# Convolution, top-key gated low-rank feed-forward and residual, in split float32

A Trainium2 kernel in raw Bass, and a series of changes to it. Each change is traced through the code, then its result is given.

The kernel walks 16 tiles, and SP, Act, PE and DVE each run their own unrolled loop over the same index `i`, with the stages of different tiles overlapped. Act rounds most float32 operands to a high part, DVE subtracts to get most of the low parts, and PE adds up three float32r products; DVE also transposes, picks the top scores, gates and adds to the residual rows, while SP loads and stores. Tiles 0 to 5 and the last two go through direct output products, and tiles 6 to 13 go in pairs through seven products, some of which use sums of blocks of `b_w`, built in the three slots of `b_sums`. Nothing but hand-written semaphores orders the engines: each wait names a count that its producers' increments reach. Slots indexed by `t % 2`, `t % XN` or a fixed number are reused, so every rewrite must be ordered behind the readers of the old contents.

## The inputs

The reference program's inputs, by name, type and shape:

~~~text
x: float32 [32, 64, 1024]
cond_128: float32 [32, 128]
fside_S_0: float32 [64]
L0_cond_weight: float32 [64, 16, 9]
L0_cond_c_weight: float32 [64, 128]
L0_ffn_A_w: float32 [512, 1024]
L0_ffn_B_w: float32 [1024, 512]
L0_ffn_Wq_w: float32 [16, 1024]
L0_ffn_keys: float32 [64, 16]
~~~

## The kernel

This version passes the check below. Parts that the changes do not touch are left out, as marked.

~~~python
from contextlib import ExitStack
import concourse.bass as bass
from concourse import mybir
ALU = mybir.AluOpType
ACT = mybir.ActivationFunctionType
F32 = mybir.dt.float32
F32R = mybir.dt.float32r
P = 128
TAKEN = -float(2**127)
SCALING = 2.0
NT = 16
TW = 5
TS = 4
FP = 6
NP = (NT - 2 - FP) // 2
TB = 4
LD = FP + 2 * NP
NN = 8
NG = 4
TG = NT // NG
NH = NN // 2
CI = 16
R = 8
LB = 128
NM = LB + 1
LK = LB // 2
L = 1024
J = 512
RD = 16
JQ = J + RD
HB = JQ // 2
E = 64
RANK = 8
JC = J // P
D = 128
SMALL_CW, SMALL_C, SMALL_B, SMALL_K, SMALL_KH, SMALL_M = 0, 64, 96, 100, 164, 228
SMALL = 229
def adaln_ffn(nc, x_blocks, x_rows, conv_w, a_wq, b_w, small, out):
    with ExitStack() as ctx:
        def sb(name, shape, dt=F32):
            return ctx.enter_context(nc.sbuf_tensor(name, shape, dt))
        def ps(name, shape):
            return ctx.enter_context(nc.psum_tensor(name, shape, F32))
        def sem(name):
            return ctx.enter_context(nc.semaphore(name))
        XB, XN = 3, 4
        XE, XO = NN * (LK + 1), NN * LK
        XS, XG = XE + XO, NH * NM
        XW = XS + XO
# ... lines 50 to 103 left out
        z_dram = nc.dram_tensor("z_dram", (2, 4, 32, 4, P), F32, kind="Internal").ap()
# ... lines 105 to 187 left out
        s_qtp = sem("s_qtp")
        s_qt = sem("s_qt")
        s_scp = sem("s_scp")
        s_nm = sem("s_nm")
        s_e = sem("s_e")
        s_dve = sem("s_dve")
        s_alone = sem("s_alone")
        s_zg = sem("s_zg")
        s_zt = sem("s_zt")
        s_zo = sem("s_zo")
        s_zi = sem("s_zi")
        s_zthi = sem("s_zthi")
        s_ztlo = sem("s_ztlo")
        s_out = sem("s_out")
        s_added = sem("s_added")
        block = ctx.enter_context(nc.Block())
        STEPS = 7
        A_DVE = (5, 7)
        A_POOL = 6
        A_ACT = tuple(r for r in range(R) if r not in A_DVE and r != A_POOL)
        def a_hi_done(r):
            if r == A_POOL:
                return s_ahp, 1
            return (s_ahd, A_DVE.index(r) + 1) if r in A_DVE else (s_ahi, A_ACT.index(r) + 1)
        def x_split_count(t, half=1):
            return 2 * t + half + 1 if t < 2 else t + 3
        BP = 4
        def w_lo_done(g):
            return (s_wlop, 1) if g == 1 else (s_wlo, max(g, 1))
        def b_lo_done(c):
            return (s_blo, c) if c else (s_blop, BP)
        def x_lo_done(t, half=1):
            return s_xlo, x_split_count(t, half)
# ... lines 221 to 224 left out
        def x_slot(t):
            return x_blk[:, t % 2 * XW:(t % 2 + 1) * XW] if t >= TW else x_blk[:, t % XB * XS:(t % XB + 1) * XS]
        def w_src(g):
            return w_raw[:, g] if g < 2 else w_late[:, g - 2]
        def out_count(t, k):
            return 2 * (t if t < FP else t - 2 * NP) + k + 1
        def zt_first(t):
            return 4 * (t % 2)
        def zt_of(tile):
            return zt_raw[tile % 2].rearrange("j tb c tl -> j c tb tl")
        def zt_half(tile, half):
            return a_raw[:, tile % 2, 0:J].rearrange("j (tb x) -> j tb x", tb=4)[:, :, 64 * half:64 * half + 64]
        def zt_at(zt, first, count):
            return zt[:, first:first + count].rearrange("j b c (tb tl) -> j (b c) tb tl", tb=4)
        def sums_at(s):
            return z_sums[:, s].rearrange("j tb (c tl) -> j c tb tl", c=JC)
        def pair_banks(m):
            if m == NP - 1:
                return p_conv[:, 0, :], p_conv[:, 1, :], p_conv[:, 2, :], p_t[:]
            return p_out[:, 0, :], p_out[:, 1, :], p_conv[:, 2, :], p_t[:]
        def rows_come(t):
            return s_xn[t % XN], 16 * (t // XN + 1)
        def x_part(x, t, half):
            if t == 0:
                return x[:, half * XG:(half + 1) * XG]
            if t == 1:
                return x[:, XE:XS] if half else x[:, 0:XE]
            return x[:, 0:XS] if t < TW else x[:, 0:3 * XO]
        def x_raw(t, half):
            return x_part(x_slot(t) if t < TW else x_slot(t)[:, NN:], t, half)
# ... lines 255 to 262 left out
        def z_bank(t, k):
            return (p_out if t == 1 else p_z)[:, k, :]
        def u_bank(pair):
            return p_z[:, 1 - pair, :]
        def scores_at(t):
            return z_bank(t, 0)[:, HB:HB + (2 if t >= TS else 1) * E]
        def parts(t):
            if t == NT - 1:
# ... lines 271 to 273 left out
        def _(sp):
            def load_blocks(t):
                if t >= TW:
                    last = max(t - 2, TW - 1)
                    sp.wait_ge(s_xhi, x_split_count(last))
                    sp.wait_ge(*x_lo_done(last))
                elif t >= XB:
                    sp.wait_ge(s_xhi, x_split_count(t - XB))
                    sp.wait_ge(*x_lo_done(t - XB))
                sp.dma_start(x_slot(t)[:, 0:XS], x_blocks[t]).then_inc(x_come(t)[0], 16)
            def load_rows(t):
                if t >= XN:
                    sp.wait_ge(s_st[t % XN], 32 * (t // XN))
                else:
                    sp.wait_ge(*b_lo_done(t))
                sp.dma_start(x_nat[:, t % XN, :], x_rows[t]).then_inc(s_xn[t % XN], 16)
            def store(t, k):
                _, lo, hi = parts(t)[k]
                sp.wait_ge(s_added, out_count(t, k))
                sp.dma_start(out[t][:, lo:hi], x_nat[:, t % XN, lo:hi]).then_inc(s_st[t % XN], 16)
            def store_half(m, row, col, s):
                t, cols = FP + 2 * m + row, slice(col * J, (col + 1) * J)
                sp.wait_ge(s, m + 1)
                sp.dma_start(out[t][:, cols], x_nat[:, t % XN, cols]).then_inc(s_st[t % XN], 16)
            def load_b(k, rows, half):
                sp.dma_start(b_sums[(0, 1, 2, 1)[k]], b_w[:, 2 * rows:2 * rows + 2, half * J:(half + 1) * J]).then_inc(s_bt[k], 16)
            sp.dma_start(w_raw[:, 0], conv_w[:, 0]).then_inc(s_w[0], 16)
            for h in range(2):
                sp.dma_start(x_part(x_slot(0), 0, h), x_part(x_blocks[0], 0, h)).then_inc(s_x0[h], 16)
            for h in range(2):
                sp.dma_start(x_part(x_slot(1), 1, h), x_part(x_blocks[1], 1, h)).then_inc(s_x1[h], 16)
            load_blocks(2)
            for r in range(R):
                sp.dma_start(a_raw[:, r, :], a_wq[:, r]).then_inc(s_a[r], 16)
            load_blocks(3)
            sp.dma_start(sm[:, SMALL_KH:SMALL], small[:, SMALL_KH:SMALL]).then_inc(s_keys, 16)
            sp.dma_start(w_raw[:, 1], conv_w[:, 1]).then_inc(s_w[1], 16)
            for c in range(JC):
                sp.dma_start(b_raw[:, c, :], b_w[:, c]).then_inc(s_b[c], 16)
            load_blocks(4)
            def z_out(t):
# ... lines 315 to 320 left out
            def z_in(t):
                sp.wait_ge(s_zo, 64 * (t + 1))
                if 2 <= t < FP + 2:
                    sp.wait_ge(s_ztlo, t - 1)
                elif t >= FP + 2:
                    m = (t - FP - 2) // 2
                    sp.wait_ge(s_zsum, 3 * m + 3)
# ... lines 328 to 337 left out
            load_rows(1)
            load_rows(2)
            load_rows(3)
            z_out(2)
            z_in(2)
            sp.wait_ge(s_alo, R)
            load_b(0, 0, 0)
            load_b(1, 0, 1)
            sp.wait_ge(s_tr, 2 * TW)
            load_b(2, 1, 1)
            for g in range(2, NG):
                sp.dma_start(w_src(g), conv_w[:, g]).then_inc(s_w[g], 16)
            store(0, 0)
            for i in range(3, NT):
                m = (i - FP - 3) // 2
                if i == TB + 3:
                    sp.wait_ge(s_btlo, 3)
                    load_b(3, 1, 0)
                if i <= FP + 1:
                    store(i - 3, 1)
                elif i >= FP + 4 and i % 2 == 0:
                    store_half(m, 0, 0, s_c11)
                elif i >= FP + 5:
                    store_half(m - 1, 1, 0, s_c21)
                if i == NT - 1:
                    load_rows(NT - 2)
                    load_rows(NT - 1)
                z_out(i)
                if i + 4 < NT:
                    load_blocks(i + 4)
                z_in(i)
                if i <= FP + 1:
                    store(i - 2, 0)
                elif i == FP + 2:
                    store(FP - 1, 1)
                elif i % 2 == 0:
                    store_half(m, 0, 1, s_c12)
                    store_half(m, 1, 1, s_c22)
                if i <= FP:
                    load_rows(i + 1)
                elif FP + 3 <= i < NT - 1 and i % 2:
                    load_rows(i - 1)
                    load_rows(i)
            store_half(NP - 1, 0, 0, s_c11)
            store_half(NP - 1, 0, 1, s_c12)
            store_half(NP - 1, 1, 1, s_c22)
            store(NT - 2, 0)
            store_half(NP - 1, 1, 0, s_c21)
            store(NT - 2, 1)
            for k in range(len(parts(NT - 1))):
# ... lines 388 to 405 left out
            def split_w(g):
                pool.wait_ge(s_whi, g + 1)
                nc.gpsimd.tensor_tensor(w_lo[:, g % 2], w_raw[:, g], w_hi[:, g % 2].bitcast(F32), ALU.subtract).then_inc(s_wlop, 1)
# ... lines 409 to 417 left out
        def _(act):
            def high(dst, src, s):
                nc.scalar.activation(dst, src, ACT.Copy).then_inc(s, 1)
            def split_w(g):
                act.wait_ge(s_w[g], 16)
                if g >= 2:
                    act.wait_ge(s_conv, 2 * TG * (g - 1))
                high(w_hi[:, g % 2], w_src(g), s_whi)
            def split_x(t, half=1):
                if t < 2:
                    act.wait_ge((s_x0, s_x1)[t][half], 16)
                else:
                    act.wait_ge(*x_come(t))
                if t >= 2:
                    act.wait_ge(s_conv, 2 * (t - 1))
                if t >= TW:
                    act.wait_ge(s_xd, 2 * (t - TW + 1))
                high(x_part(x_hi[:, t % 2], t, half), x_raw(t, half), s_xhi)
            def sum_w(g):
                act.wait_ge(s_ws, g)
                if g >= 2:
                    act.wait_ge(s_conv, 2 * TG * (g - 1))
                high(ws_hi[:, g % 2], ws_raw[:], s_wshi)
# ... lines 441 to 454 left out
            def add_u_shared(t):
# ... lines 456 to 465 left out
                last.then_inc(s_cu, 1)
            def split_h(t):
                act.wait_ge(s_tr, 2 * (t + 1))
                if t >= 2:
                    act.wait_ge(s_z, t - 1)
                high(h_hi[:, t % 2], h_t[:], s_hhi)
            def split_a(r):
                act.wait_ge(s_a[r], 16)
                high(a_hi[:, r, :], a_raw[:, r, :], s_ahi)
            def split_b(c):
                act.wait_ge(s_b[c], 16)
                high(b_hi[:, c, :], b_raw[:, c, :], s_bhi)
            def split_z(t):
                if t == LD:
                    act.wait_ge(s_p2, NP)
                elif t == LD + 1:
                    act.wait_ge(s_p3, NP)
                elif t >= 2:
                    act.wait_ge(s_out, out_count(t - 2, 1))
                act.wait_ge(s_zi, 16 * (t + 1))
                high(zt_at(zt_hi, zt_first(t), 2), zt_of(t), s_zthi)
            def split_z1(m):
                if m:
                    act.wait_ge(s_p2, m)
                else:
                    act.wait_ge(s_out, out_count(FP - 2, 1))
                act.wait_ge(s_zi, 16 * (FP + 2 * m + 1))
                high(zt_at(zt_hi, 0, 2), zt_of(FP + 2 * m), s_z1hi)
            def split_z12(m):
                if m:
                    act.wait_ge(s_p6, m)
                act.wait_ge(s_zsum, 3 * m + 2)
                high(zt_at(zt_hi, 2, 2), sums_at(1), s_z12hi)
            def split_z34(m):
                if m:
                    act.wait_ge(s_p3, m)
                else:
                    act.wait_ge(s_out, out_count(FP - 1, 1))
                act.wait_ge(s_zsum, 3 * m + 3)
                high(zt_at(zt_hi, 4, 2), sums_at(0), s_z34hi)
            def split_z22(m):
                if m:
                    act.wait_ge(s_p4, m)
                act.wait_ge(s_zi, 16 * (FP + 2 * m + 2))
                high(zt_at(zt_hi, 6, 1), zt_of(FP + 2 * m + 1)[:, 2:4], s_z22hi)
            def split_bt(k):
                act.wait_ge(s_btsum, k + 1)
                high(bt_hi[:, k], b_sums[(0, 0, 1, 0)[k]], s_bthi)
            def copy_xy(m):
                x, y, _, _ = pair_banks(m)
                act.wait_ge(s_p1, m + 1)
                if m == 0:
                    act.wait_ge(s_added, out_count(FP - 1, 1))
                elif m < NP - 1:
                    act.wait_ge(s_c12, m)
                high(y, x, s_xy)
            def copy_yz(m):
                _, y, _, z = pair_banks(m)
                act.wait_ge(s_p6, m + 1)
                if m:
                    act.wait_ge(s_c21, m)
                high(z, y, s_yz)
            def copy_zx(m):
# ... lines 529 to 531 left out
                high(x, z, s_zx)
            def take_q(i):
                act.wait_ge(s_zq, i + 1)
                if i == 0:
                    act.wait_ge(s_qz, 1)
                if 1 <= i < TS:
                    act.wait_ge(s_qtp, i)
                if i > TS:
                    act.wait_ge(s_qd, i - TS)
                query = z_bank(i, 1)[:, J - HB:HB]
                if i < TS:
                    high(q_w[:, 0:RD], query, s_q)
                else:
                    high(q_s[:].rearrange("t (k d) -> t k d", k=2), query.unsqueeze(1).to_broadcast([P, 2, RD]), s_q)
            def copy_q(i):
                act.wait_ge(s_qtp, i + 1)
                high(q_f[:], p_conv[:, 2, 0:P], s_qt)
            def split_q(i):
                act.wait_ge(s_qd, i - TS + 1)
                high(q_hi[:], q_x[:], s_qhi)
            def spread_q(i):
                act.wait_ge(s_qlo, i - TS + 1)
                act.wait_ge(s_scp, i)
                if i == TS:
# ... lines 556 to 564 left out
            def exp(i):
                act.wait_ge(s_nm, i + 1)
                nc.scalar.activation(e_all[:], sc[:], ACT.Exp, bias=neg_max[:]).then_inc(s_e, 1)
# ... lines 568 to 574 left out
            add_u(0, 1)
            split_x(2)
            split_h(0)
            for r in A_ACT:
                split_a(r)
            add_u(1)
            split_x(3)
            add_u(2)
            take_q(0)
            split_h(1)
            copy_q(0)
            add_u(3)
            exp(0)
            split_h(2)
            split_x(4)
            split_keys()
            take_q(1)
            split_w(1)
            copy_q(1)
            split_b(0)
            split_b(1)
            take_q(2)
            exp(1)
            copy_q(2)
            split_h(3)
            split_z(0)
            split_b(2)
            split_b(3)
            add_u(4)
            exp(2)
            sum_w(1)
            split_x(5)
            take_q(3)
            split_z(1)
            split_h(4)
            for i in range(3, NT):
                m = (i - FP - 3) // 2
                if i > 3:
                    take_q(i)
                if i < TS:
                    copy_q(i)
                else:
                    split_q(i)
                    spread_q(i)
                if i + 2 < NT:
                    add_u_shared(i + 2)
                exp(i)
                if i >= FP + 4 and i % 2 == 0:
                    copy_zx(m)
                if FP + 3 <= i < NT - 1 and i % 2:
                    copy_xy(m)
                if i == NT - 2:
                    copy_xy(NP - 1)
                if i <= FP:
                    split_z(i - 1)
                if i == FP + 1:
                    split_z1(0)
                if i >= FP + 2 and i % 2 == 0:
                    split_z12((i - FP - 2) // 2)
                if FP + 3 <= i < NT - 1 and i % 2:
                    split_z34(m)
                    split_z22(m)
                if i + 3 < NT:
                    split_x(i + 3)
                if i in (5, 7):
                    split_w(i // 2)
                    sum_w(i // 2)
                if i + 2 < NT:
                    split_h(i + 2)
                if TB <= i < TB + 4:
                    split_bt(i - TB)
                if FP + 3 <= i < NT - 1 and i % 2:
                    split_z1(m + 1)
                    copy_yz(m)
                if i == NT - 2:
                    split_z34(NP - 1)
                    split_z22(NP - 1)
            copy_yz(NP - 1)
            split_z(NT - 2)
            copy_zx(NP - 1)
            split_z(NT - 1)
        @block.tensor
        def _(pe):
            def direct(t, half, ab, k, first, last):
                w, x = ((w_hi, x_hi), (w_hi, x_lo), (w_lo, x_hi))[k]
                blocks = x[:, t % 2, half * XG:(half + 1) * XG] if t == 0 else x[:, t % 2, 0:XS]
                samples = NH if t == 0 else NN
                even, odd = blocks[:, 0:samples * (LK + 1)], blocks[:, samples * (LK + 1):]
                for s, part in enumerate((odd, even[:, samples:]) if ab else (even[:, 0:samples * LK], odd)):
                    mm = nc.tensor.matmul(conv_rows(t, half)[:, ab, :], w[:, t // TG % 2, s, :], part,
                                          start=first and s == 0, stop=last and s == 1)
                return mm
            def products_u(pair):
# ... lines 668 to 691 left out
            def conv_direct(t, ks):
# ... lines 693 to 700 left out
                for k in ks:
# ... lines 702 to 705 left out
                    for ab in range(2):
                        mm = direct(t, 0, ab, k, k == 0, k == 1)
                        if k == 1:
                            mm.then_inc(s_conv, 1)
            def conv_products(t, dst, ws, part, onto):
                for k, (w, x) in enumerate(((ws[0], x_hi), (ws[1], x_hi), (ws[0], x_lo))):
                    if x is x_lo:
# ... lines 713 to 715 left out
                return mm
            def conv_sum(t):
                g = t // TG
                if t == TW or t % TG == 0:
                    pe.wait_ge(s_wshi, g)
                    pe.wait_ge(s_wslo, g)
                    pe.wait_ge(s_whi, g + 1)
                    pe.wait_ge(*w_lo_done(g))
                pe.wait_ge(s_xhi, x_split_count(t))
                if t == TW:
                    pe.wait_ge(*rows_done(t - 1))
                else:
                    pe.wait_ge(s_tr, 2 * t)
                conv_products(t, p_conv[:, 1, :], (ws_hi[:, g % 2, :], ws_lo[:, g % 2, :]), 1, False).then_inc(s_cs, 1)
# ... lines 730 to 735 left out
            def conv(t):
                conv_direct(t, (0, 2, 1))
            def z_product(t, k, banks, chunks):
                if chunks[0] == 0:
                    if k == 0 and 1 in banks:
                        pe.wait_ge(s_hhi, t + 1)
                        if t == 0:
                            pe.wait_ge(s_u, 2)
                        if t == 1:
                            pe.wait_ge(*rows_done(1))
                        if t == 2:
                            pe.wait_ge(s_zg, 2)
                        if t >= 3:
                            pe.wait_ge(s_zg, 2 * t - 1)
                    if k == 0 and 1 not in banks and t >= 3:
                        pe.wait_ge(s_zg, 2 * t)
                    if k == 1 and 1 in banks:
                        pe.wait_ge(s_hlo, t + 1)
                h, a = ((h_hi, a_hi), (h_lo, a_hi), (h_hi, a_lo))[k]
                for r in chunks:
                    if t == 0 and k == 0:
                        pe.wait_ge(*a_hi_done(r))
                    if t == 0 and k == 2:
                        pe.wait_ge(s_alo, r + 1)
                    for b in banks:
                        mm = nc.tensor.matmul(z_bank(t, b)[:, 0:HB], h[:, t % 2, r, :], a[:, r, b * HB:(b + 1) * HB],
                                              start=k == 0 and r == 0, stop=k == 2 and r == R - 1)
                        if k == 2 and r == R - 1:
                            mm.then_inc(s_zq if b else s_z, 1)
            def turn_q(i):
                pe.wait_ge(s_q, i + 1)
                if i == 0:
                    pe.wait_ge(s_ident, 1)
                    pe.wait_ge(s_u, 1)
                if i >= 1:
                    pe.wait_ge(s_qt, i)
                nc.tensor.transpose(p_conv[:, 2, 0:P], q_w[:], ident[:]).then_inc(s_qtp, 1)
            def scores(i):
                if i < TS:
                    pe.wait_ge(s_qt, i + 1)
                else:
                    pe.wait_ge(s_qsp, i - TS + 1)
                if i == TS:
                    pe.wait_ge(s_klo, 1)
                queries, keys = (q_t[:], k_r[:]) if i >= TS else (q_f[:], sm[:, SMALL_K:SMALL_K + E])
                nc.tensor.matmul(scores_at(i), queries, keys, start=True, stop=True).then_inc(s_scp, 1)
            def out_high(t, k):
# ... lines 783 to 787 left out
                if t == LD:
                    pe.wait_ge((s_c22, s_c12)[k], NP - 1)
                elif k < 2 and t >= 1:
                    pe.wait_ge(s_added, out_count(t - 1, k))
# ... lines 792 to 806 left out
            def out_part(t, k):
                out_high(t, k)
                out_low(t, k)
            def b_part(rows, half):
                at = slice(2 * rows, 2 * rows + 2), slice(half * J, (half + 1) * J)
                return b_hi[:, at[0], at[1]], b_lo[:, at[0], at[1]]
            def b_sum(k, m):
                if m == 0:
                    pe.wait_ge(s_bthi, k + 1)
                    pe.wait_ge(s_btlo, k + 1)
                return bt_hi[:, k], bt_lo[:, k]
            def product(dst, block, part, onto):
                high, low = part
                for c in range(2):
# ... lines 821 to 842 left out
            def product_2(m):
                pe.wait_ge(s_xy, m + 1)
                product(pair_banks(m)[0], 1, b_part(1, 0), True).then_inc(s_p2, 1)
# ... lines 846 to 856 left out
            def product_3(m):
                product(pair_banks(m)[1], 5, b_part(1, 1), True).then_inc(s_p3, 1)
# ... lines 859 to 875 left out
            conv_direct(3, (0,))
            turn_q(0)
            conv_direct(3, (2, 1))
            scores(0)
            for k in range(3):
                z_product(1, k, (1, 0), range(R))
            z_product(2, 0, (1,), range(R))
            turn_q(1)
            z_product(2, 1, (1,), range(R))
            scores(1)
            z_product(2, 2, (1,), range(R))
            z_product(2, 0, (0,), range(R))
            z_product(2, 1, (0,), range(R // 2))
            turn_q(2)
            z_product(2, 1, (0,), range(R // 2, R))
            z_product(2, 2, (0,), range(R))
            scores(2)
            conv(4)
            out_high(0, 0)
            out_high(0, 1)
            out_low(0, 0)
            out_low(0, 1)
            for i in range(3, NT):
                m = (i - FP - 3) // 2
                for k in range(3):
                    z_product(i, k, (1,), range(R))
                if TS <= i < NT - 2:
                    conv_sum(i + 2)
                z_product(i, 0, (0,), range(R))
                z_product(i, 1, (0,), range(R))
                if i < TS:
                    turn_q(i)
                z_product(i, 2, (0,), range(R))
                if i < TS:
                    conv_sum(i + 2)
                scores(i)
                if i <= FP:
                    out_part(i - 2, 0)
                    conv_pair(i + 2)
                    out_part(i - 2, 1)
                elif i <= FP + 2:
                    out_part(FP - 1, i - FP - 1)
                    conv_pair(i + 2)
                elif i == NT - 2:
                    product_7(m)
                    product_3(m)
                    product_1(NP - 1)
                    product_4(m)
                elif i == NT - 1:
                    product_6(m)
                    product_5(m)
# ... lines 927 to 930 left out
                    product_4(m)
                elif i % 2:
                    product_1(m)
                    product_5(m)
# ... lines 935 to 947 left out
        def _(dve):
            def low(dst, src, hi, s):
                nc.vector.tensor_tensor(dst, src, hi.bitcast(F32), ALU.subtract).then_inc(s, 1)
            def split_w(g):
                dve.wait_ge(s_whi, g + 1)
                low(w_lo[:, g % 2], w_src(g), w_hi[:, g % 2], s_wlo)
            def split_x(t, half=1):
                dve.wait_ge(s_xhi, x_split_count(t, half))
                low(x_part(x_lo[:, t % 2], t, half), x_raw(t, half), x_part(x_hi[:, t % 2], t, half), s_xlo)
            def sum_w(g):
                dve.wait_ge(s_w[g], 16)
                nc.vector.tensor_tensor(ws_raw[:], w_src(g)[:, 0], w_src(g)[:, 1], ALU.add).then_inc(s_ws, 1)
            def split_ws(g):
                dve.wait_ge(s_wshi, g)
                low(ws_lo[:, g % 2], ws_raw[:], ws_hi[:, g % 2], s_wslo)
# ... lines 963 to 970 left out
            def turn_h(t, part):
                h_rows = h_t[:].rearrange("l k (n c) -> l n k c", n=NN)
                dve.wait_ge(*rows_done(t, part))
                if t >= 1 and part == 0:
                    dve.wait_ge(s_hhi, t)
                    dve.wait_ge(s_hlo, t)
                if t == 0:
                    half = slice(part * NH, (part + 1) * NH)
                    dst, src = h_rows[:, half], h_c[:, 0, half, :].rearrange("q n (k c) -> q n k c", c=CI)
                else:
                    dst = h_rows[:, :, part * R // 2:(part + 1) * R // 2, :]
                    if t < TW:
                        src = h_c[:, t % 2, :, part * LK:(part + 1) * LK].rearrange("q n (k c) -> q n k c", c=CI)
                    else:
                        src = p_conv[:, part].rearrange("q (k c n) -> q n k c", n=NN, c=CI)
                nc.vector.transpose(dst, src).then_inc(s_tr, 1)
            def split_h(t):
                dve.wait_ge(s_hhi, t + 1)
                low(h_lo[:, t % 2], h_t[:], h_hi[:, t % 2], s_hlo)
            def split_a(r):
                dve.wait_ge(*a_hi_done(r))
                low(a_lo[:, r, :], a_raw[:, r, :], a_hi[:, r, :], s_alo)
            def round_a(r):
                dve.wait_ge(s_a[r], 16)
                nc.vector.tensor_copy(a_hi[:, r, :], a_raw[:, r, :]).then_inc(s_ahd, 1)
            def split_b(c):
                dve.wait_ge(s_bhi, c + 1)
                low(b_lo[:, c, :], b_raw[:, c, :], b_hi[:, c, :], s_blo)
            def split_z(t):
                dve.wait_ge(s_zthi, out_count(t, 1) // 2)
                low(zt_at(zt_lo, zt_first(t), 2), zt_of(t), zt_at(zt_hi, zt_first(t), 2), s_ztlo)
            def split_z1(m):
                dve.wait_ge(s_z1hi, m + 1)
                low(zt_at(zt_lo, 0, 2), zt_of(FP + 2 * m), zt_at(zt_hi, 0, 2), s_z1lo)
            def split_z12(m):
                dve.wait_ge(s_z12hi, m + 1)
                low(zt_at(zt_lo, 2, 2), sums_at(1), zt_at(zt_hi, 2, 2), s_z12lo)
            def split_z34(m):
                dve.wait_ge(s_z34hi, m + 1)
                low(zt_at(zt_lo, 4, 2), sums_at(0), zt_at(zt_hi, 4, 2), s_z34lo)
            def split_z22(m):
                dve.wait_ge(s_z22hi, m + 1)
                low(zt_at(zt_lo, 6, 1), zt_of(FP + 2 * m + 1)[:, 2:4], zt_at(zt_hi, 6, 1), s_z22lo)
            def sum_z31(m):
                a = FP + 2 * m
                dve.wait_ge(s_zi, 16 * (a + 2))
                step = JQ + 64
                ends = a_raw[:].rearrange("j r x -> j (r x)")[:, 0:2 * step].rearrange("j (s x) -> j s x", s=2)
                ends = ends[:, :, 0:J].rearrange("j s (tb x) -> j s tb x", tb=4)[:, :, :, 0:64]
                nc.vector.tensor_tensor(z_sums[:, :, :, 0:64], ends, zt_half(a + 1, 0).unsqueeze(1).to_broadcast([P, 2, 4, 64]),
                                        ALU.subtract).then_inc(s_zsum, 1)
            def sum_z2(m):
                dve.wait_ge(s_zsum, 3 * m + 1)
                nc.vector.scalar_tensor_tensor(out=z_sums[:, 1, :, 64:P], in0=zt_half(FP + 2 * m, 0), scalar=-1.0,
                                               in1=z_sums[:, 1, :, 0:64], op0=ALU.mult, op1=ALU.subtract).then_inc(s_zsum, 1)
            def sum_z4(m):
                dve.wait_ge(s_zsum, 3 * m + 2)
                nc.vector.scalar_tensor_tensor(out=z_sums[:, 0, :, 64:P], in0=zt_half(FP + 2 * m, 1), scalar=-1.0,
                                               in1=z_sums[:, 1, :, 64:P], op0=ALU.mult, op1=ALU.subtract).then_inc(s_zsum, 1)
            def sum_b(k):
                dst, other = ((0, 1), (0, 2), (1, 2), (0, 1))[k]
                for load in ((0, 1), (2,), (), (3,))[k]:
                    dve.wait_ge(s_bt[load], 16)
                nc.vector.tensor_tensor(b_sums[dst], b_sums[dst], b_sums[other], ALU.add).then_inc(s_btsum, 1)
            def split_bt(k):
                dve.wait_ge(s_bthi, k + 1)
                low(bt_lo[:, k], b_sums[(0, 0, 1, 0)[k]], bt_hi[:, k], s_btlo)
            def split_keys():
                dve.wait_ge(s_khi, 2)
                low(k_r[:, E:2 * E], sm[:, SMALL_KH:SMALL_KH + E], k_hi[:], s_klo)
            def turn_q(i):
                dve.wait_ge(s_q, i + 1)
                nc.vector.transpose(q_x[:], q_s[:]).then_inc(s_qd, 1)
            def split_q(i):
                dve.wait_ge(s_qhi, i - TS + 1)
                dve.wait_ge(s_scp, i)
                nc.vector.scalar_tensor_tensor(out=q_c[:], in0=q_hi[:].bitcast(F32), scalar=sm[:, SMALL_M:SMALL_M + 1],
                                               in1=q_x[:], op0=ALU.mult, op1=ALU.add).then_inc(s_qlo, 1)
            def copy_scores(i):
                dve.wait_ge(s_scp, i + 1)
                scored = scores_at(i)
                if i < TS:
                    nc.vector.tensor_copy(sc[:], scored).then_inc(s_dve, 1)
                else:
                    nc.vector.tensor_reduce(sc[:], scored.rearrange("t (k e) -> t e k", k=2), axis=mybir.AxisListType.X,
                                            op=ALU.add).then_inc(s_dve, 1)
            def step(i, n):
                dve.wait_ge(s_dve, STEPS * i + n)
            def step_alone(i, n):
                step(i, n)
                dve.sem_inc(s_alone, 1)
            def top_first(i):
                step_alone(i, 1)
                nc.vector.max(top_a[:], sc[:]).then_inc(s_dve, 1)
# ... lines 1065 to 1079 left out
            def invert(i):
                step(i, 6)
                nc.vector.reciprocal(e_inv[:], e_sum[:]).then_inc(s_dve, 1)
            def gate(i):
                step(i, 7)
                dve.wait_ge(s_z, i + 1)
                for k, lo, hi in ((1, HB, J), (0, 0, HB)):
                    es = slice(lo // RANK, hi // RANK)
                    nc.vector.scalar_tensor_tensor(
                        out=z_g[:, lo:hi].rearrange("t (e k) -> t e k", k=RANK),
                        in0=z_bank(i, k)[:, 0:hi - lo].rearrange("t (e k) -> t e k", k=RANK), scalar=e_inv[:, 0:1],
                        in1=e_top[:, es].unsqueeze(2).to_broadcast([P, es.stop - es.start, RANK]),
                        op0=ALU.mult, op1=ALU.mult).then_inc(s_zg, 1)
            def turn_z(i):
                dve.wait_ge(s_zg, 2 * (i + 1))
                if i >= 1:
                    dve.wait_ge(s_zo, 64 * i)
                nc.vector.transpose(z_t.rearrange("p (q c tl) -> p c q tl", q=4, c=JC),
                                    z_g[:].rearrange("p (c q jl) -> p c q jl", c=JC, q=4)).then_inc(s_zt, 1)
            def add(t, k):
                src, lo, hi = parts(t)[k]
                dve.wait_ge(s_out, out_count(t, k))
                if k == 0:
                    dve.wait_ge(*rows_come(t))
                nc.vector.scalar_tensor_tensor(out=x_nat[:, t % XN, lo:hi], in0=src, scalar=SCALING,
                                               in1=x_nat[:, t % XN, lo:hi], op0=ALU.mult, op1=ALU.add).then_inc(s_added, 1)
            def add_5(m):
                a, cols = FP + 2 * m, slice(J, 2 * J)
                dve.wait_ge(s_p5, m + 1)
                dve.wait_ge(*rows_come(a))
                dve.wait_ge(*rows_come(a + 1))
                both = x_nat[:, a % XN:a % XN + 2, cols]
                nc.vector.scalar_tensor_tensor(out=both, in0=pair_banks(m)[2].unsqueeze(1).to_broadcast([P, 2, J]), scalar=-SCALING,
                                               in1=both, op0=ALU.mult, op1=ALU.add).then_inc(s_vadd, 1)
            def add_half(m, row, col, bank, scale, s):
                rows = x_nat[:, (FP + 2 * m + row) % XN, col * J:(col + 1) * J]
                nc.vector.scalar_tensor_tensor(out=rows, in0=pair_banks(m)[bank], scalar=scale, in1=rows,
                                               op0=ALU.mult, op1=ALU.add).then_inc(s, 1)
            def add_11(m):
                dve.wait_ge(s_p2, m + 1)
                add_half(m, 0, 0, 0, SCALING, s_c11)
            def add_12(m):
                dve.wait_ge(s_vadd, m + 1)
                dve.wait_ge(s_p3, m + 1)
                add_half(m, 0, 1, 1, -SCALING, s_c12)
            def add_22(m):
                dve.wait_ge(s_vadd, m + 1)
                dve.wait_ge(s_zx, m + 1)
                add_half(m, 1, 1, 0, -SCALING, s_c22)
            def add_21(m):
                dve.wait_ge(s_p4, m + 1)
                add_half(m, 1, 0, 3, SCALING, s_c21)
            def add_bias(pair):
                gs = slice(2 * pair, 2 * pair + 2)
                dve.wait_ge(s_up, pair + 1)
                nc.vector.tensor_tensor(u[:, gs], u_bank(pair)[:, 0:2 * P].rearrange("c (g n) -> c g n", n=P)[:, :, 0:32],
                                        sm[:, SMALL_B + 2 * pair:SMALL_B + 2 * pair + 2].unsqueeze(2).to_broadcast([P, 2, 32]),
                                        ALU.add).then_inc(s_u, 1)
            dve.wait_ge(s_small, 16)
            nc.vector.tensor_copy(cw[:, 0:2], sm[:, SMALL_CW:SMALL_CW + 2 * CI].rearrange("d (g c) -> d g c", c=CI)
# ... lines 1140 to 1197 left out
            gate(2)
            sum_w(1)
            differ(5, 0)
            differ(5, 1)
# ... lines 1202 to 1204 left out
            turn_h(4, 1)
            split_x(5)
            split_z(1)
            add(0, 0)
            split_h(4)
            for i in range(3, NT):
                m = (i - FP - 3) // 2
                if i + 3 < NT:
                    differ(i + 3, 0)
                copy_scores(i)
                top_first(i)
                if i + 3 < NT:
                    differ(i + 3, 1)
                take_first(i)
                if i <= FP + 1:
                    add(i - 3, 1)
                if FP + 5 <= i < NT - 1 and i % 2:
                    add_21(m - 1)
                top_second(i)
                take_second(i)
                weigh(i)
                invert(i)
                gate(i)
                turn_z(i)
                if i + 2 < NT:
                    turn_h(i + 2, 0)
                    turn_h(i + 2, 1)
                if i <= FP:
                    split_z(i - 1)
                if i == 3:
                    split_keys()
                if i in (5, 7):
                    split_w(i // 2)
                    split_ws(i // 2)
                if i <= FP + 1:
                    add(i - 2, 0)
                if i == FP + 1:
                    split_z1(0)
                if TB <= i < TB + 4:
                    sum_b(i - TB)
                if i == FP + 2:
                    sum_z31(0)
                    add(FP - 1, 1)
                    sum_z2(0)
                    sum_z4(0)
                elif i >= FP + 4 and i % 2 == 0:
                    sum_z31(m + 1)
                    add_12(m)
                    sum_z2(m + 1)
                    add_22(m)
                    sum_z4(m + 1)
                elif FP + 3 <= i < NT - 1:
                    add_5(m)
                    split_z34(m)
                    split_z22(m)
                    add_11(m)
                if i >= FP + 2 and i % 2 == 0:
                    split_z12((i - FP - 2) // 2)
                if i + 3 < NT:
                    split_x(i + 3)
                if i in (4, 6):
                    sum_w(i // 2)
                if i == NT - 2:
                    split_z34(NP - 1)
                if TS <= i + 1 < NT:
                    turn_q(i + 1)
                if i < NT - 3:
                    split_h(i + 2)
                if TS <= i + 1 < NT:
                    split_q(i + 1)
                if i == NT - 3:
                    split_h(i + 2)
                if TB <= i < TB + 4:
                    split_bt(i - TB)
                if FP + 3 <= i < NT - 1 and i % 2:
                    split_z1(m + 1)
                if i == NT - 2:
                    split_z22(NP - 1)
                    add_21(NP - 2)
            add_5(NP - 1)
            add_11(NP - 1)
            split_z(NT - 2)
            add_12(NP - 1)
            add_22(NP - 1)
            split_z(NT - 1)
            add(NT - 2, 0)
            add_21(NP - 1)
            add(NT - 2, 1)
            add(NT - 1, 0)
            add(NT - 1, 1)
            add(NT - 1, 2)
def laid_out(x, cond, bias, conv_w, cond_w, A_w, B_w, Wq_w, keys):
    import numpy as np
    padded = np.zeros((32, 64, R * NM), np.float32)
    padded[:, :, 4:4 + L] = x
    blocks = padded.reshape(32 // NN, NN, NG, CI, NM, R).transpose(2, 0, 3, 5, 1, 4).reshape(NT, P, NN, NM)
    def by_kind(b):
        b = np.moveaxis(b, -1, -2)
        return np.concatenate([b[..., 0::2, :].reshape(*b.shape[:-2], -1), b[..., 1::2, :].reshape(*b.shape[:-2], -1)], axis=-1)
# ... lines 1304 to 1315 left out
    def chunked(m):
        return m.reshape(-1, 2, 32, 2, 2, 4).transpose(5, 2, 3, 1, 4, 0).reshape(P, R, -1)
# ... lines 1318 to 1322 left out
    small[:, SMALL_B:SMALL_B + NG] = np.tile(bias.reshape(NG, CI).T, (R, 1))
    small[:, SMALL_K:SMALL_K + E] = np.tile(keys.T, (P // RD, 1))
# ... lines 1325 to 1328 left out
_INS = ["x", "cond_128", "fside_S_0", "L0_cond_weight", "L0_cond_c_weight", "L0_ffn_A_w", "L0_ffn_B_w",
        "L0_ffn_Wq_w", "L0_ffn_keys"]
def kernel(**inputs):
# ... lines 1332 to 1336 left out
    for name, a in laid_out(*(np.asarray(inputs[n]) for n in _INS)).items():
        a = np.ascontiguousarray(a)
        arrays[f"in_{name}"] = a
        args.append(nc.dram_tensor(f"in_{name}", a.shape, mybir.dt.from_np(a.dtype), kind="ExternalInput").ap())
    args.append(nc.dram_tensor("out_dram", (NT, P, L), F32, kind="ExternalOutput").ap())
# ... lines 1342 to 1346 left out
~~~

## The check

Each version is built for the chip and then run in the instruction-level simulator with its race detector on. The run must end, and the outputs must be finite and agree with the reference within bounds. A version can fail by a data race (a PSUM bank conflict among them), a semaphore race, a deadlock, NaN or inf, wrong values, a read of memory that it has not written, or a refusal by the build. The simulator fills memory that was never written with NaN and refuses most reads of bytes that still belong to an earlier tile.

## Change 1, to the kernel above

~~~diff
--- before.py
+++ after.py
@@ -13,7 +13,7 @@
 TS = 4
 FP = 6
 NP = (NT - 2 - FP) // 2
-TB = 4
+TB = 3
 LD = FP + 2 * NP
 NN = 8
 NG = 4
@@ -625,17 +625,15 @@
                     copy_xy(m)
                 if i == NT - 2:
                     copy_xy(NP - 1)
+                if i + 3 < NT:
+                    split_x(i + 3)
                 if i <= FP:
                     split_z(i - 1)
                 if i == FP + 1:
                     split_z1(0)
-                if i >= FP + 2 and i % 2 == 0:
-                    split_z12((i - FP - 2) // 2)
                 if FP + 3 <= i < NT - 1 and i % 2:
                     split_z34(m)
                     split_z22(m)
-                if i + 3 < NT:
-                    split_x(i + 3)
                 if i in (5, 7):
                     split_w(i // 2)
                     sum_w(i // 2)
@@ -643,6 +641,8 @@
                     split_h(i + 2)
                 if TB <= i < TB + 4:
                     split_bt(i - TB)
+                if i >= FP + 2 and i % 2 == 0:
+                    split_z12((i - FP - 2) // 2)
                 if FP + 3 <= i < NT - 1 and i % 2:
                     split_z1(m + 1)
                     copy_yz(m)
@@ -1226,6 +1226,8 @@
                 invert(i)
                 gate(i)
                 turn_z(i)
+                if i + 3 < NT:
+                    split_x(i + 3)
                 if i + 2 < NT:
                     turn_h(i + 2, 0)
                     turn_h(i + 2, 1)
@@ -1236,51 +1238,53 @@
                 if i in (5, 7):
                     split_w(i // 2)
                     split_ws(i // 2)
-                if i <= FP + 1:
-                    add(i - 2, 0)
                 if i == FP + 1:
                     split_z1(0)
+                if i - TB in (1, 2, 4):
+                    split_bt(i - TB - 1)
                 if TB <= i < TB + 4:
                     sum_b(i - TB)
+                if FP + 3 <= i < NT - 1 and i % 2:
+                    add_5(m)
+                    split_z34(m)
+                    split_z22(m)
                 if i == FP + 2:
                     sum_z31(0)
-                    add(FP - 1, 1)
                     sum_z2(0)
-                    sum_z4(0)
                 elif i >= FP + 4 and i % 2 == 0:
                     sum_z31(m + 1)
                     add_12(m)
                     sum_z2(m + 1)
+                if i in (4, 6):
+                    sum_w(i // 2)
+                if TS <= i + 1 < NT - 1:
+                    turn_q(i + 1)
+                if i <= FP + 1:
+                    add(i - 2, 0)
+                elif i == FP + 2:
+                    add(FP - 1, 1)
+                elif i % 2 == 0:
                     add_22(m)
-                    sum_z4(m + 1)
-                elif FP + 3 <= i < NT - 1:
-                    add_5(m)
-                    split_z34(m)
-                    split_z22(m)
+                elif i < NT - 1:
                     add_11(m)
+                if TS <= i + 1 < NT - 1:
+                    split_q(i + 1)
+                if i >= FP + 2 and i % 2 == 0:
+                    sum_z4((i - FP - 2) // 2)
+                if i + 2 < NT:
+                    split_h(i + 2)
                 if i >= FP + 2 and i % 2 == 0:
                     split_z12((i - FP - 2) // 2)
-                if i + 3 < NT:
-                    split_x(i + 3)
-                if i in (4, 6):
-                    sum_w(i // 2)
-                if i == NT - 2:
-                    split_z34(NP - 1)
-                if TS <= i + 1 < NT:
-                    turn_q(i + 1)
-                if i < NT - 3:
-                    split_h(i + 2)
-                if TS <= i + 1 < NT:
-                    split_q(i + 1)
-                if i == NT - 3:
-                    split_h(i + 2)
-                if TB <= i < TB + 4:
-                    split_bt(i - TB)
+                if i == TB + 2:
+                    split_bt(2)
                 if FP + 3 <= i < NT - 1 and i % 2:
                     split_z1(m + 1)
                 if i == NT - 2:
+                    split_z34(NP - 1)
                     split_z22(NP - 1)
                     add_21(NP - 2)
+                    turn_q(NT - 1)
+                    split_q(NT - 1)
             add_5(NP - 1)
             add_11(NP - 1)
             split_z(NT - 2)
~~~

The change sets `TB` to 3, moves Act's `split_x` earlier and `split_z12` later, and reorders DVE's splits, sums, adds and `turn_q` within the loop. Two things are to be checked: whether everything PE and Act need before `take_q(i + 1)` precedes DVE's `turn_q(i + 1)`, and whether `split_bt(k)` has read its `b_sums` slot before `sum_b` or `load_b` rewrites it.

DVE's `turn_q(i + 1)` waits for `s_q` at `i + 2`. Act gives it in `take_q(i + 1)`, at the head of its trip `i + 1`, after PE's first three `z_product` calls of that trip. So Act and PE must finish trip `i` without DVE work that stands behind `turn_q`. Act needs `turn_h(i + 2, 1)` for `split_h`, `sum_b(i - TB)` for `split_bt` and `sum_z2` for `split_z12`; all stand in front. `sum_z4` stands behind, but `split_z34` wants it only in the next odd trip. PE's `out_high(i - 2, 0)` wants `add(i - 3, 0)`, from DVE's previous trip. In trip 14 Act runs `split_z34(NP - 1)` before `take_q(15)`; there `turn_q(NT - 1)` follows `sum_z4`.

`sum_b(1)` and `sum_b(3)` rewrite slot 0 in trips 4 and 6. `split_bt(0)` and `split_bt(1)` precede them, in trips 4 and 5; each waits for `s_bthi`, so Act has read. `split_bt(2)` ends trip 5, and `load_b(3, 1, 0)` waits for `s_btlo` at 3 before it refills slot 1.

Verdict: it passes the check.

Result: the version passed the check.

## Change 2, on top of change 1

~~~diff
--- before.py
+++ after.py
@@ -296,7 +296,7 @@
                 sp.wait_ge(s, m + 1)
                 sp.dma_start(out[t][:, cols], x_nat[:, t % XN, cols]).then_inc(s_st[t % XN], 16)
             def load_b(k, rows, half):
-                sp.dma_start(b_sums[(0, 1, 2, 1)[k]], b_w[:, 2 * rows:2 * rows + 2, half * J:(half + 1) * J]).then_inc(s_bt[k], 16)
+                sp.dma_start(b_sums[(0, 1, 2, 2)[k]], b_w[:, 2 * rows:2 * rows + 2, half * J:(half + 1) * J]).then_inc(s_bt[k], 16)
             sp.dma_start(w_raw[:, 0], conv_w[:, 0]).then_inc(s_w[0], 16)
             for h in range(2):
                 sp.dma_start(x_part(x_slot(0), 0, h), x_part(x_blocks[0], 0, h)).then_inc(s_x0[h], 16)
@@ -350,8 +350,8 @@
             store(0, 0)
             for i in range(3, NT):
                 m = (i - FP - 3) // 2
-                if i == TB + 3:
-                    sp.wait_ge(s_btlo, 3)
+                if i == TB + 2:
+                    sp.wait_ge(s_btsum, 3)
                     load_b(3, 1, 0)
                 if i <= FP + 1:
                     store(i - 3, 1)
@@ -509,7 +509,7 @@
                 act.wait_ge(s_zi, 16 * (FP + 2 * m + 2))
                 high(zt_at(zt_hi, 6, 1), zt_of(FP + 2 * m + 1)[:, 2:4], s_z22hi)
             def split_bt(k):
-                act.wait_ge(s_btsum, k + 1)
+                act.wait_ge(s_btsum, (1, 3, 2, 4)[k])
                 high(bt_hi[:, k], b_sums[(0, 0, 1, 0)[k]], s_bthi)
             def copy_xy(m):
                 x, y, _, _ = pair_banks(m)
@@ -609,7 +609,7 @@
             split_h(4)
             for i in range(3, NT):
                 m = (i - FP - 3) // 2
-                if i > 3:
+                if i > 3 and not (FP + 3 <= i < NT - 1 and i % 2):
                     take_q(i)
                 if i < TS:
                     copy_q(i)
@@ -634,13 +634,17 @@
                 if FP + 3 <= i < NT - 1 and i % 2:
                     split_z34(m)
                     split_z22(m)
+                if TB < i < TB + 3:
+                    split_bt(i - TB - 1)
+                if TB + 2 <= i < TB + 4:
+                    split_bt(i - TB)
                 if i in (5, 7):
                     split_w(i // 2)
                     sum_w(i // 2)
                 if i + 2 < NT:
                     split_h(i + 2)
-                if TB <= i < TB + 4:
-                    split_bt(i - TB)
+                if FP + 2 <= i < NT - 2 and i % 2 == 0:
+                    take_q(i + 1)
                 if i >= FP + 2 and i % 2 == 0:
                     split_z12((i - FP - 2) // 2)
                 if FP + 3 <= i < NT - 1 and i % 2:
@@ -899,9 +903,12 @@
                 m = (i - FP - 3) // 2
                 for k in range(3):
                     z_product(i, k, (1,), range(R))
-                if TS <= i < NT - 2:
+                late = FP + 2 <= i < FP + 4
+                if TS <= i < NT - 2 and not late:
                     conv_sum(i + 2)
                 z_product(i, 0, (0,), range(R))
+                if late:
+                    conv_sum(i + 2)
                 z_product(i, 1, (0,), range(R))
                 if i < TS:
                     turn_q(i)
@@ -1028,8 +1035,8 @@
                 nc.vector.scalar_tensor_tensor(out=z_sums[:, 0, :, 64:P], in0=zt_half(FP + 2 * m, 1), scalar=-1.0,
                                                in1=z_sums[:, 1, :, 64:P], op0=ALU.mult, op1=ALU.subtract).then_inc(s_zsum, 1)
             def sum_b(k):
-                dst, other = ((0, 1), (0, 2), (1, 2), (0, 1))[k]
-                for load in ((0, 1), (2,), (), (3,))[k]:
+                dst, other = ((0, 1), (0, 2), (1, 2), (0, 2))[k]
+                for load in ((0, 1), (), (2,), (3,))[k]:
                     dve.wait_ge(s_bt[load], 16)
                 nc.vector.tensor_tensor(b_sums[dst], b_sums[dst], b_sums[other], ALU.add).then_inc(s_btsum, 1)
             def split_bt(k):
@@ -1240,10 +1247,13 @@
                     split_ws(i // 2)
                 if i == FP + 1:
                     split_z1(0)
-                if i - TB in (1, 2, 4):
+                if TB < i < TB + 3:
                     split_bt(i - TB - 1)
-                if TB <= i < TB + 4:
-                    sum_b(i - TB)
+                if TB <= i < TB + 3:
+                    sum_b((0, 1, 3)[i - TB])
+                if i == TB + 3:
+                    split_bt(2)
+                    split_bt(3)
                 if FP + 3 <= i < NT - 1 and i % 2:
                     add_5(m)
                     split_z34(m)
@@ -1273,10 +1283,10 @@
                     sum_z4((i - FP - 2) // 2)
                 if i + 2 < NT:
                     split_h(i + 2)
+                if i == TB:
+                    sum_b(2)
                 if i >= FP + 2 and i % 2 == 0:
                     split_z12((i - FP - 2) // 2)
-                if i == TB + 2:
-                    split_bt(2)
                 if FP + 3 <= i < NT - 1 and i % 2:
                     split_z1(m + 1)
                 if i == NT - 2:
~~~

The change loads the fourth block into `b_sums[2]`, runs `sum_b` in the order 0, 2, 1, 3, and shifts `split_bt`, some `take_q` calls and two `conv_sum` calls. Two things are to be checked: whether `s_btsum` at 3 means that both sums reading `b_sums[2]` are done before `load_b(3, 1, 0)`, and whether Act's counts `(1, 3, 2, 4)` name the sums that `split_bt` reads.

With `TB` at 3, DVE runs `sum_b(0)` and then `sum_b(2)` in trip 3, `sum_b(1)` in trip 4 and `sum_b(3)` in trip 5, so `s_btsum` reads 1, 2, 3, 4. The old `b_sums[2]` is read by sums 2 and 1 alone; `split_bt` reads slots 0 and 1. At 3 both readers are done, and SP refills the slot at `i == 5`. SP's trip 4 needs nothing later than `add(2, 0)` in DVE's trip 4, so the load never waits for DVE's trip 5, where `sum_b(3)` waits for `s_bt[3]`.

The counts `(1, 3, 2, 4)` are the places of sums 0, 1, 2, 3 in that order. Act still splits in the order 0, 1, 2, 3, so `s_bthi` at `k + 1` names `k`. DVE's `split_bt(0)` and `split_bt(1)` precede the sums that rewrite slot 0, and nothing rewrites slot 1 after `sum_b(2)`.

The moved `take_q(i + 1)` needs PE's first products of trip `i + 1`, which precede that trip's paired products and do not use the later `split_z12`. The late `conv_sum` writes `p_conv`, while `z_product` accumulates in `p_z`.

Verdict: it passes the check.

Result: the version passed the check.

## Change 3, to the kernel above

~~~diff
--- before.py
+++ after.py
@@ -11,9 +11,9 @@
 NT = 16
 TW = 5
 TS = 4
-FP = 6
+FP = 4
 NP = (NT - 2 - FP) // 2
-TB = 4
+TB = 3
 LD = FP + 2 * NP
 NN = 8
 NG = 4
~~~

The change lowers `FP` from 6 to 4 and `TB` from 4 to 3, so two more tiles go through the paired products and the `b_sums` work starts one iteration earlier. Two things are to be checked: whether `bt_hi` and `bt_lo` are complete before the first products read them, and whether the stores, `load_rows` and `z_in` waits derived from `FP` are all satisfiable in the new order.

With `TB = 3`, sums and splits 0 to 3 run in trips 3 to 6. `load_b(3, 1, 0)` comes at SP's `i == 6`, after `s_btlo` at 3, which DVE gives at the end of trip 5. Paired products start at `i == FP + 3`, now 7. Act and DVE finish `split_bt(3)` in trip 6, ahead of their first waits for a paired product, `copy_xy(0)` and `add_5(0)` in trip 7. For `m == 0`, `b_sum` waits for `s_bthi` and `s_btlo` at `k + 1`, and both arrive.

Four tiles now use `add` ahead of the pairs; `add(3, 1)` in DVE's trip 6 brings `s_added` to `out_count(3, 1)`, which is 8, for `store(3, 1)` in SP's trip 6. `load_rows(6)` and `load_rows(7)` in SP's trip 7 want `s_st` at 32, both halves of tiles 2 and 3, already stored. `z_in(5)` wants `s_ztlo` at 4, from `split_z(3)` in DVE's trip 4. `z_in(6)` wants `s_zsum` at 3, from `sum_z4(0)` in trip 6. `NP` is 5, so `z_in(15)` wants 15, three sums for each of five pairs. `out_count(14, 0)` is 9, the next add after eight.

Verdict: it passes the check.

Result: the version passed the check.

## Change 4, to the kernel above

~~~diff
--- before.py
+++ after.py
@@ -13,7 +13,8 @@
 TS = 4
 FP = 6
 NP = (NT - 2 - FP) // 2
-TB = 4
+TB = 3
+SD = 2
 LD = FP + 2 * NP
 NN = 8
 NG = 4
@@ -200,6 +201,8 @@
         s_ztlo = sem("s_ztlo")
         s_out = sem("s_out")
         s_added = sem("s_added")
+        s_seed = sem("s_seed")
+        s_scaled = sem("s_scaled")
         block = ctx.enter_context(nc.Block())
         STEPS = 7
         A_DVE = (5, 7)
~~~

The change sets `TB` to 3, defines a constant `SD`, and allocates semaphores `s_seed` and `s_scaled`, with no other line edited. Two things are to be checked: whether the loads behind `s_bt` and the wait on `s_btlo` before `load_b(3, 1, 0)` fit `sum_b` starting one iteration earlier, and whether the kernel's semaphores, with these two, stay within what the build can allocate.

DVE now runs `sum_b(0)` to `sum_b(3)` in trips 3 to 6. Loads 0, 1 and 2 stand ahead of SP's loop, behind `s_alo` at 8 and `s_tr` at 10; the tenth `s_tr` is `turn_h(4, 1)`, ahead of DVE's loop. So `sum_b(0)` in trip 3 and `sum_b(1)` in trip 4 find their blocks coming. Load 3 is issued at SP's `i == 6`, after `s_btlo` at 3. DVE's `split_bt(2)` gives that at the end of trip 5, and SP's own trip 5 needs nothing later than `add(3, 0)` in the same DVE trip. `sum_b(3)` in trip 6 therefore gets `s_bt[3]`. Each `split_bt` on DVE closes its trip, behind Act's `s_bthi`, so slot 0 is read before the next sum rewrites it, and slot 1 before the load.

The printed lines name some 110 semaphores, list members included. `s_seed` and `s_scaled` add two, and the Trainium skill's overview gives a NeuronCore 256. No line waits for or raises the two, and nothing reads `SD`, so they change no order between engines.

Verdict: it passes the check.

Result: the version passed the check.

## Change 5, on top of change 3

~~~diff
--- before.py
+++ after.py
@@ -625,6 +625,8 @@
                     copy_xy(m)
                 if i == NT - 2:
                     copy_xy(NP - 1)
+                if i + 3 < NT:
+                    split_x(i + 3)
                 if i <= FP:
                     split_z(i - 1)
                 if i == FP + 1:
@@ -641,6 +643,11 @@
                     sum_w(i // 2)
                 if i + 2 < NT:
                     split_h(i + 2)
+                if FP + 3 <= i < NT - 1 and i % 2:
+                    split_z34(m)
+                    split_z22(m)
+                if i >= FP + 2 and i % 2 == 0:
+                    split_z12((i - FP - 2) // 2)
                 if TB <= i < TB + 4:
                     split_bt(i - TB)
                 if FP + 3 <= i < NT - 1 and i % 2:
@@ -1226,6 +1233,8 @@
                 invert(i)
                 gate(i)
                 turn_z(i)
+                if i + 3 < NT:
+                    split_x(i + 3)
                 if i + 2 < NT:
                     turn_h(i + 2, 0)
                     turn_h(i + 2, 1)
@@ -1242,45 +1251,46 @@
                     split_z1(0)
                 if TB <= i < TB + 4:
                     sum_b(i - TB)
+                if FP + 3 <= i < NT - 1 and i % 2:
+                    add_5(m)
+                    split_z34(m)
+                    split_z22(m)
+                    add_11(m)
                 if i == FP + 2:
                     sum_z31(0)
                     add(FP - 1, 1)
                     sum_z2(0)
-                    sum_z4(0)
                 elif i >= FP + 4 and i % 2 == 0:
                     sum_z31(m + 1)
                     add_12(m)
                     sum_z2(m + 1)
+                if i in (4, 6):
+                    sum_w(i // 2)
+                if TS <= i + 1 < NT - 1:
+                    turn_q(i + 1)
+                if i == FP + 2:
+                    sum_z4(0)
+                elif i >= FP + 4 and i % 2 == 0:
                     add_22(m)
                     sum_z4(m + 1)
-                elif FP + 3 <= i < NT - 1:
-                    add_5(m)
-                    split_z34(m)
-                    split_z22(m)
-                    add_11(m)
+                elif i + 2 < NT:
+                    split_h(i + 2)
+                if TS <= i + 1 < NT - 1:
+                    split_q(i + 1)
                 if i >= FP + 2 and i % 2 == 0:
+                    if i + 2 < NT:
+                        split_h(i + 2)
                     split_z12((i - FP - 2) // 2)
-                if i + 3 < NT:
-                    split_x(i + 3)
-                if i in (4, 6):
-                    sum_w(i // 2)
-                if i == NT - 2:
-                    split_z34(NP - 1)
-                if TS <= i + 1 < NT:
-                    turn_q(i + 1)
-                if i < NT - 3:
-                    split_h(i + 2)
-                if TS <= i + 1 < NT:
-                    split_q(i + 1)
-                if i == NT - 3:
-                    split_h(i + 2)
                 if TB <= i < TB + 4:
                     split_bt(i - TB)
                 if FP + 3 <= i < NT - 1 and i % 2:
                     split_z1(m + 1)
                 if i == NT - 2:
+                    split_z34(NP - 1)
                     split_z22(NP - 1)
                     add_21(NP - 2)
+                    turn_q(NT - 1)
+                    split_q(NT - 1)
             add_5(NP - 1)
             add_11(NP - 1)
             split_z(NT - 2)
~~~

The change adds calls of `split_x`, `split_z34`, `split_z22` and `split_z12` to Act's loop and reorders DVE's loop, with `split_x` and `add_5` earlier. Two things are to be checked: whether `s_xhi` and the write of `x_hi` stay in step with `x_split_count`, and whether `s_z34hi`, `s_z22hi` and `s_z12hi` rise once for each `m` that their waiters count.

Each `split_x` call raises `s_xhi` once, and `x_split_count` allows 9 for tile 6 and 10 for tile 7. The call added ahead of `split_z` leaves the older one standing, so Act's trip `i == 3` runs `split_x(6)` twice and moves `s_xhi` from 8 to 10. Both calls write the same bytes of `x_hi[:, 0]`, and their waits on `x_come(6)`, `s_conv` and `s_xd` are the same, met before the first write. Between them runs only `split_z(2)`, which waits for `s_out` at 2 and `s_zi` at 48, from `out_low(0, 1)` and `z_in(2)` ahead of the loops. No wait orders the second write of `x_hi` behind the first, which is a data race.

The pair splits are doubled too. `split_z12(0)` runs twice from `i == FP + 2`, which is 6, so `s_z12hi` reads 2 where DVE's `split_z12(1)` expects the second pair. `s_z34hi` and `s_z22hi` double from trip 7. The false 10 in `s_xhi` also releases DVE's `split_x(7)` in trip 4. All these act after trip 3, so the race on `x_hi` is met first.

Verdict: it fails with a data race.

Result: the version failed with a data race.

~~~text
RaceCondition: Single-core race (core 0)
WRITE(x_hi) without proper synchronization with prior op WRITE(x_hi) which is Activation instruction #91, but this WRITE is only synchronized with Activation instructions through #81.
Prior Instruction I-555 : ACT Activation wait:S[s_xd]>=4 out=[dt.float32r@x_hi_set:[[3072, 128], [1, 1536]]] in=[dt.float32@x_blk_set+8:[[3096, 128], [1, 1536]], 0, 1, 0] func=ActivationFunctionType.Copy  update:S[s_xhi]++1
Current Instruction I-562 : ACT Activation wait:S[s_xd]>=4 out=[dt.float32r@x_hi_set:[[3072, 128], [1, 1536]]] in=[dt.float32@x_blk_set+8:[[3096, 128], [1, 1536]], 0, 1, 0] func=ActivationFunctionType.Copy  update:S[s_xhi]++1
~~~

## Change 6, on top of change 2

~~~diff
--- before.py
+++ after.py
@@ -1265,36 +1265,36 @@
                     sum_z31(m + 1)
                     add_12(m)
                     sum_z2(m + 1)
+                    add_22(m)
+                    sum_z4(m + 1)
+                elif FP + 3 <= i < NT - 1:
+                    add_5(m)
+                    split_z34(m)
+                    split_z22(m)
+                    add_11(m)
+                if i >= FP + 2 and i % 2 == 0:
+                    split_z12((i - FP - 2) // 2)
+                if i + 3 < NT:
+                    split_x(i + 3)
                 if i in (4, 6):
                     sum_w(i // 2)
-                if TS <= i + 1 < NT - 1:
+                if i == NT - 2:
+                    split_z34(NP - 1)
+                if TS <= i + 1 < NT:
                     turn_q(i + 1)
-                if i <= FP + 1:
-                    add(i - 2, 0)
-                elif i == FP + 2:
-                    add(FP - 1, 1)
-                elif i % 2 == 0:
-                    add_22(m)
-                elif i < NT - 1:
-                    add_11(m)
-                if TS <= i + 1 < NT - 1:
+                if i < NT - 3:
+                    split_h(i + 2)
+                if TS <= i + 1 < NT:
                     split_q(i + 1)
-                if i >= FP + 2 and i % 2 == 0:
-                    sum_z4((i - FP - 2) // 2)
-                if i + 2 < NT:
+                if i == NT - 3:
                     split_h(i + 2)
-                if i == TB:
-                    sum_b(2)
-                if i >= FP + 2 and i % 2 == 0:
-                    split_z12((i - FP - 2) // 2)
+                if TB <= i < TB + 4:
+                    split_bt(i - TB)
                 if FP + 3 <= i < NT - 1 and i % 2:
                     split_z1(m + 1)
                 if i == NT - 2:
-                    split_z34(NP - 1)
                     split_z22(NP - 1)
                     add_21(NP - 2)
-                    turn_q(NT - 1)
-                    split_q(NT - 1)
             add_5(NP - 1)
             add_11(NP - 1)
             split_z(NT - 2)
~~~

The change rewrites the end of DVE's loop: several calls return to an earlier order, `split_x` and `split_bt` calls are added, and `add(i - 2, 0)`, `add(FP - 1, 1)`, `sum_z4(0)` and `sum_b(2)` go. Two things are to be checked: whether `s_btsum` reaches 3 before `sum_b(3)` waits for `load_b(3, 1, 0)`, and whether `s_added` reaches every `out_count(t, k)` awaited.

The added `split_bt(0)` ends DVE's trip 3 and waits for `s_bthi` at 1, which Act gives in its trip 4 behind `exp(4)`, whose scores DVE copies only in trip 4: a deadlock. Past it, without `sum_b(2)`, `s_btsum` would reach only 2 in trip 4, while Act's `split_bt(1)` and SP's `load_b(3, 1, 0)` wait for 3 and `sum_b(3)` waits for that load, so 3 is never reached. `add(i - 2, 0)` is gone as well: `s_added` would get its 3 from `add(1, 1)` in trip 4, and `store(1, 0)`, which waits for 3, would send a half that was never added to.

These faults act at the end of trip 3 or later. Earlier in trip 3, `split_x(i + 3)` already runs right behind `turn_z`, and the new call repeats it. The two `split_x(6)` calls write the same `x_lo[:, 0]`, and both wait only for `s_xhi` at 9, met the first time. In between stand `turn_h`, `split_z(2)`, `split_keys` and `sum_b(0)`; their waits concern tile 5, older splits or loads, and none awaits the `s_xlo` that the first call raises. The second write of `x_lo` is unordered against the first: a data race, in the loop's first trip. The doubled `s_xlo` would also announce tile 7 early.

Verdict: it fails with a data race.

Result: the version failed with a data race.

~~~text
RaceCondition: Single-core race (core 0)
WRITE(x_lo) without proper synchronization with prior op WRITE(x_lo) which is DVE instruction #95, but this WRITE is only synchronized with DVE instructions through #93.
Prior Instruction I-2863 : DVE TensorTensor wait:S[s_xhi]>=9 out=[dt.float32r@x_lo_set:[[3072, 128], [1, 1536]]] in=[dt.float32@x_blk_set+8:[[3096, 128], [1, 1536]], dt.float32@x_hi_set:[[3072, 128], [1, 1536]]] op=AluOpType.subtract  update:S[s_xlo]++1
Current Instruction I-2878 : DVE TensorTensor wait:S[s_xhi]>=9 out=[dt.float32r@x_lo_set:[[3072, 128], [1, 1536]]] in=[dt.float32@x_blk_set+8:[[3096, 128], [1, 1536]], dt.float32@x_hi_set:[[3072, 128], [1, 1536]]] op=AluOpType.subtract  update:S[s_xlo]++1
~~~
